# A change to a kernel

A Trainium2 kernel in Tile. Each change is traced through the code before it is run; then its result is given, and at the end why.

## The inputs

From the reference program:

~~~python
kernel_name = 'mk_conv_attn_hybrid_d2_conv_nchw256_7828d5'
~~~

The reference program's inputs, by name, type and shape:

~~~text
x: float32 [8, 256, 32, 32]
L0_conv_w_qkv: float32 [256, 1536]
L0_conv_b_qkv: float32 [1536]
L0_conv_w_out: float32 [512, 256]
L0_conv_b_out: float32 [256]
L1_attn_W: float32 [256, 256]
L1_ffn_router_w: float32 [8, 256]
L1_ffn_w1: float32 [8, 256, 256]
L1_ffn_b1: float32 [8, 256]
L1_ffn_w2: float32 [8, 256, 256]
L1_ffn_b2: float32 [8, 256]
~~~

## The kernel

This version passes the check below.

~~~python
from contextlib import ExitStack, nullcontext
import concourse.bass as bass
import concourse.tile as tile
from concourse import mybir
from concourse.bass import ts
from concourse.masks import make_identity
from concourse._compat import with_exitstack
from concourse.ap import dram_disjoint_views
F32 = mybir.dt.float32
I32 = mybir.dt.int32
AF = mybir.ActivationFunctionType
ALU = mybir.AluOpType
AX = mybir.AxisListType
@with_exitstack
def kernel_body(
    ctx: ExitStack,
    tc: tile.TileContext,
    x: bass.AP,
    w_qkv: bass.AP,
    b_qkv: bass.AP,
    w_out: bass.AP,
    b_out: bass.AP,
    W: bass.AP,
    router_w: bass.AP,
    w1: bass.AP,
    b1: bass.AP,
    w2: bass.AP,
    b2: bass.AP,
    out: bass.AP,
):
    nc = tc.nc
    P = 128
    B, C, S = x.shape
    E, D, FF = w1.shape
    INNER = w_out.shape[0]
    DK = 64
    SCALE = DK ** (-0.5)
    NCC = C // P
    NT = S // P
    NH2 = S // 512
    NPAIR = INNER // P
    NFC = FF // P
    GROUPS = [list(range(B - 1))]
    R = 2
    BR = R * P
    WROW = NCC * FF + NFC * D + NFC + D
    NWB = 3
    NXB = NWB + 1
    dram = ctx.enter_context(tc.tile_pool(name="dram", bufs=1, space=bass.MemoryType.DRAM))
    const = ctx.enter_context(tc.tile_pool(name="const", bufs=1))
    one = ctx.enter_context(tc.tile_pool(name="one", bufs=1))
    two = ctx.enter_context(tc.tile_pool(name="two", bufs=2))
    four = ctx.enter_context(tc.tile_pool(name="four", bufs=4))
    expp = ctx.enter_context(tc.tile_pool(name="expp", bufs=6))
    small = ctx.enter_context(tc.tile_pool(name="small", bufs=6))
    rowp = ctx.enter_context(tc.tile_pool(name="rowp", bufs=3))
    keep = ctx.enter_context(tc.tile_pool(name="keep", bufs=8))
    ps_big = ctx.enter_context(tc.tile_pool(name="ps_big", bufs=3, space=bass.MemoryType.PSUM))
    ps_acc = ctx.enter_context(tc.tile_pool(name="ps_acc", bufs=2, space=bass.MemoryType.PSUM))
    def big(name):
        return ps_big.tile([P, 1024], F32, tag="big", name=name)
    def acc(name):
        return ps_acc.tile([P, 512], F32, tag="acc", name=name)
    scrap = const.tile([P, 512], F32, name="scrap")
    nc.vector.memset(scrap, 0.0)
    ps = acc("ps_idle")
    for _ in range(3):
        nc.tensor.matmul(ps, scrap[:, :P], scrap, start=True, stop=True)
    def load_x(b):
        xT = two.tile([P, NCC, S], F32, tag="xT", name=f"xT_{b}")
        nc.sync.dma_start(xT, x[b].rearrange("(cc p) s -> p cc s", p=P))
        return xT
    wqkv = const.tile([P, NCC, 3, INNER], F32, name="wqkv")
    w_raw = one.tile([P, NCC, 3 * INNER], F32, tag="res", name="w_raw")
    next_x = two.tile([P, NCC, S], F32, tag="xT", name="xT_0")
    for cc in range(NCC):
        nc.sync.dma_start(next_x[:, cc, :], x[0, ts(cc, P), :])
        nc.sync.dma_start(w_raw[:, cc, :], w_qkv[ts(cc, P), :])
    for t in (2, 0, 1):
        for cc in range(NCC):
            copy = nc.scalar.copy if cc == 0 else nc.vector.tensor_copy
            copy(
                wqkv[:, cc, t, :].rearrange("p (h d) -> p h d", d=DK),
                w_raw[:, cc, :].rearrange("p (h t d) -> p h t d", t=3, d=DK)[:, :, t, :],
            )
    b_src = b_qkv.rearrange("(h t d) -> t h d", t=3, d=DK)
    b_rows = two.tile([NPAIR, 2, P], F32, tag="xb", name="b_rows")
    for t in range(2):
        nc.sync.dma_start(
            b_rows[:, t, :].rearrange("g (h d) -> g h d", d=DK),
            b_src[t].rearrange("(g h) d -> g h d", h=2),
        )
    b_v = const.tile([P, INNER], F32, name="b_v")
    nc.sync.dma_start(
        b_v.rearrange("p (h d) -> p h d", d=DK), b_src[2].partition_broadcast(P)
    )
    wo = const.tile([P, NPAIR, C], F32, name="wo")
    nc.sync.dma_start(wo, w_out.rearrange("(g p) c -> p g c", p=P))
    b_o = const.tile([P, C], F32, name="b_o")
    nc.sync.dma_start(b_o, b_out.partition_broadcast(P))
    W_rows = two.tile([P, NCC, D], F32, tag="tr", name="W_rows")
    nc.gpsimd.dma_start(W_rows, W.rearrange("(ec p) d -> p ec d", p=P))
    r_rows = two.tile([E, D], F32, tag="hb", name="r_rows")
    nc.gpsimd.dma_start(r_rows, router_w)
    b1_rows = four.tile([E * NFC, P], F32, tag="vs", name="b1_rows")
    nc.gpsimd.dma_start(b1_rows, b1.rearrange("e (fc p) -> (e fc) p", p=P))
    ident = const.tile([P, P], F32, name="ident")
    make_identity(nc, ident)
    rank = const.tile([P, NT, E], F32, name="rank")
    for e in range(E):
        nc.gpsimd.memset(rank[:, :, e : e + 1], float(E - e))
    e_iota = const.tile([P, E], F32, name="e_iota")
    nc.gpsimd.iota(
        e_iota, [[1, E]], base=0, channel_multiplier=0, allow_small_or_imprecise_dtypes=True
    )
    NBMAX = max(2 * len(g) * S // BR + E - 1 for g in GROUPS)
    b_iota = const.tile([P, NBMAX], F32, name="b_iota")
    nc.gpsimd.iota(
        b_iota, [[1, NBMAX]], base=0, channel_multiplier=0, allow_small_or_imprecise_dtypes=True
    )
    p_iota = const.tile([P, 1], F32, name="p_iota")
    nc.gpsimd.iota(
        p_iota, [[1, 1]], base=0, channel_multiplier=1, allow_small_or_imprecise_dtypes=True
    )
    r_iota = const.tile([P, 1], F32, name="r_iota")
    nc.gpsimd.iota(
        r_iota, [[1, 1]], base=0, channel_multiplier=R, allow_small_or_imprecise_dtypes=True
    )
    ones = const.tile([P, P], F32, name="ones")
    nc.gpsimd.memset(ones, 1.0)
    before = const.tile([P, P], F32, name="before")
    nc.gpsimd.affine_select(
        before,
        ones,
        pattern=[[1, P]],
        base=0,
        channel_multiplier=-1,
        compare_op=ALU.is_gt,
        fill=0.0,
    )
    later = const.tile([P, E, NT], F32, name="later")
    nc.gpsimd.memset(later, 1.0)
    nc.gpsimd.memset(later[:, :, 0:1], 0.0)
    wpack = dram.tile([E * P, WROW], F32, name="wpack")
    wbs = [const.tile([P, WROW], F32, name=f"wb_{i}") for i in range(NWB)]
    ps = acc("ps_bqk")
    for t in range(2):
        nc.tensor.transpose(ps[:, ts(t, NPAIR)], b_rows[:, t, :], ident[:NPAIR, :NPAIR])
    b_qk = const.tile([P, 2, NPAIR], F32, name="b_qk")
    nc.vector.tensor_copy(b_qk.rearrange("p t g -> p (t g)"), ps[:, : 2 * NPAIR])
    b_qks = const.tile([P, 2, NPAIR], F32, name="b_qks")
    nc.vector.tensor_scalar_mul(b_qks[:, 0, :], b_qk[:, 0, :], SCALE)
    nc.vector.tensor_copy(b_qks[:, 1, :], b_qk[:, 1, :])
    ps = acc("ps_W")
    for ec in range(NCC):
        for dc in range(NCC):
            nc.tensor.transpose(
                ps[:, dc * D + ec * P : dc * D + (ec + 1) * P], W_rows[:, ec, ts(dc, P)], ident
            )
    WT = const.tile([P, NCC, D], F32, name="WT")
    nc.vector.tensor_copy(WT.rearrange("p dc e -> p (dc e)"), ps)
    ps = acc("ps_r")
    for dc in range(NCC):
        nc.tensor.transpose(ps[:, ts(dc, E)], r_rows[:, ts(dc, P)], ident[:E, :E])
    NG, GC = 4, P // 4
    rT = const.tile([P, NCC, GC], F32, name="rT")
    nc.vector.memset(rT, 0.0)
    nc.vector.tensor_copy(rT[:, :, :E], ps[:, : NCC * E].rearrange("p (dc e) -> p dc e", e=E))
    ps = acc("ps_b1")
    nc.tensor.transpose(ps[:, : E * NFC], b1_rows, ident[: E * NFC, : E * NFC])
    b1T = const.tile([P, E * NFC], F32, name="b1T")
    nc.vector.tensor_copy(b1T, ps[:, : E * NFC])
    def bcast(t, n):
        return t.unsqueeze(2).to_broadcast([P, NT, n])
    def layer_norm(t, dst, eps, name):
        mv = small.tile([P, NT, 2], F32, tag="mv", name=f"mv_{name}")
        for i in range(NT):
            st = small.tile([P, nc.vector.BN_STATS_DIM], F32, tag="st", name=f"st_{name}_{i}")
            nc.vector.bn_stats(st, t[:, i, :])
            nc.vector.bn_aggr(mv[:, i, :], st)
        rstd = small.tile([P, NT], F32, tag="rstd", name=f"rstd_{name}")
        nc.vector.tensor_scalar_add(rstd, mv[:, :, 1], eps)
        nc.scalar.activation(rstd, rstd, AF.Sqrt)
        nc.vector.reciprocal(rstd, rstd)
        for i in range(NT):
            nc.vector.tensor_scalar(
                dst[:, i, :], t[:, i, :], mv[:, i, 0:1], rstd[:, i : i + 1], ALU.subtract, ALU.mult
            )
    def to_channels(t, dst, name):
        for cc in range(NCC):
            pt = big(f"pt_{name}_{cc}")
            for i in range(NT):
                nc.tensor.transpose(pt[:, ts(i, P)], t[:, i, ts(cc, P)], ident)
            nc.vector.tensor_copy(dst[:, cc, :], pt)
    def prepare():
        zero = wbs[0][:, : 2 * D]
        with tc.issue_after(evicted[0, 0, 1].ins):
            nc.vector.memset(zero, 0.0)
        def fill(group):
            per = E * group.cap // (2 * P)
            return [
                nc.sync.dma_start(
                    group.rows.rearrange("(p c r) d -> p c (r d)", p=P, r=2)[:, c : c + 32],
                    zero.unsqueeze(1).to_broadcast([P, 32, 2 * D]),
                )
                for c in range(0, per, 32)
            ]
        first = fill(groups[0])[0]
        with tc.issue_after(first.ins):
            pack()
    def pack():
        wp = wpack.rearrange("(e p) c -> e p c", p=P)
        for dc in range(NCC):
            nc.sync.dma_start(
                wp[:, :, ts(dc, FF)], w1.rearrange("e (dc p) f -> dc e p f", p=P)[dc]
            )
        at = NCC * FF
        for fc in range(NFC):
            nc.sync.dma_start(
                wp[:, :, at + fc * D : at + (fc + 1) * D],
                w2.rearrange("e (fc p) d -> fc e p d", p=P)[fc],
            )
        at += NFC * D
        nc.sync.dma_start(
            wpack.rearrange("(e p) c -> p e c", p=P)[:, :, at : at + NFC],
            b1T.rearrange("p (e fc) -> p e fc", fc=NFC),
        )
        at += NFC
        for e in range(E):
            nc.sync.dma_start(wp[e, :, at : at + D], b2[e].partition_broadcast(P))
    evicted = {}
    def evict(dst, pq, g, t, scalar):
        scale = SCALE if t == 0 else 1.0
        if scalar:
            return nc.scalar.activation(
                dst, pq, AF.Identity, bias=b_qks[:, t, g : g + 1], scale=scale
            )
        return nc.vector.tensor_scalar(
            dst, pq, b_qk[:, t, g : g + 1], scale, ALU.add, ALU.mult
        )
    def project(b, xT, g, t, scalar=False):
        pq = big(f"pqk_{b}_{g}_{t}")
        dst = two.tile([P, S], F32, tag=f"qk{t}", name=f"qk{t}_{b}_{g}")
        for n in range(NH2):
            for cc in range(NCC):
                mm = nc.tensor.matmul(
                    pq[:, ts(n, 512)],
                    wqkv[:, cc, t, ts(g, P)],
                    xT[:, cc, ts(n, 512)],
                    start=(cc == 0),
                    stop=(cc == NCC - 1),
                )
                if n > 0:
                    tc.declare_no_dep(mm.ins, evicted[b, g, t].ins, reason="the other bank")
            evicted[b, g, t] = evict(dst[:, ts(n, 512)], pq[:, ts(n, 512)], g, t, scalar)
        return dst
    class Begin:
        def __init__(self, b, xT):
            self.b, self.xT = b, xT
            self.v = None
            self.qks = [[]]
            self.todo = list(range(NT))
        def values(self, n, single=False):
            b = self.b
            if self.v is None:
                self.v = one.tile([P, NT, INNER], F32, tag="v", name=f"v_{b}")
            now, self.todo = self.todo[:n], self.todo[n:]
            if single:
                pvs = [acc(f"pv_{b}_{i}") for i in now]
            else:
                pv = big(f"pv_{b}_{now[0]}")
                pvs = [pv[:, ts(at, 512)] for at in range(n)]
            for i, pv in zip(now, pvs):
                for cc in range(NCC):
                    nc.tensor.matmul(
                        pv,
                        self.xT[:, cc, ts(i, P)],
                        wqkv[:, cc, 2, :],
                        start=(cc == 0),
                        stop=(cc == NCC - 1),
                    )
            for i, pv in zip(now, pvs):
                nc.vector.tensor_add(self.v[:, i, :], pv, b_v)
        def project(self, scalar):
            t = len(self.qks[0])
            self.qks[0].append(project(self.b, self.xT, 0, t, scalar))
        def at(self, place):
            if place == "norm 1" or place == "norm 2":
                self.project(True)
            self.values(1)
        def all(self):
            for _ in range(3):
                self.values(2)
            for _ in range(2):
                self.project(False)
        def rest(self):
            assert len(self.todo) == 2
            self.values(2, single=True)
    def nothing(_):
        pass
    def layer0(b, xT, begun, routing):
        v, qks = begun.v, begun.qks
        array = None
        res = one.tile([P, NPAIR, S], F32, tag="res", name=f"res_{b}")
        steps = [(g, j) for g in range(NPAIR) for j in range(NT)]
        LAG = 2
        seconds = {}
        pss, firsts, nmaxes, exps, sums, vss = {}, {}, {}, {}, {}, {}
        po = None
        def score(at, h, n):
            g, j = steps[at]
            q, k = qks[g]
            if n == 0:
                pss[at, h] = big(f"psc_{b}_{g}_{j}_{h}")
            r = slice(h * DK, (h + 1) * DK)
            mm = nc.tensor.matmul(
                pss[at, h][:, ts(n, 512)], k[r, ts(j, P)], q[r, ts(n, 512)], start=True, stop=True
            )
            if n == 1:
                tc.declare_no_dep(mm.ins, firsts.pop((at, h)).ins, reason="the other bank")
        def first_max(at, h):
            g, j = steps[at]
            nmax = small.tile([P, 1], F32, tag="nmax1", name=f"nmax1_{b}_{g}_{j}_{h}")
            firsts[at, h] = nc.vector.tensor_reduce(
                nmax, pss[at, h][:, ts(0, 512)], AX.X, ALU.max, negate=True
            )
            nmaxes[at, h] = nmax
        def soften(at, h):
            g, j = steps[at]
            ps = pss.pop((at, h))
            if h == 0:
                sums[at] = small.tile([P, 2], F32, tag="sums", name=f"sums_{b}_{g}_{j}")
            nmax = small.tile([P, 1], F32, tag="nmax", name=f"nmax_{b}_{g}_{j}_{h}")
            seconds[h] = nc.vector.tensor_scalar(
                scrap,
                ps[:, ts(1, 512)],
                -1.0,
                nmaxes.pop((at, h)),
                ALU.mult,
                ALU.min,
                accum_out=nmax,
            )
            ex = expp.tile([P, 1024], F32, tag="exps", name=f"ex_{b}_{g}_{j}_{h}")
            nc.scalar.activation(
                ex, ps, AF.Exp, bias=nmax, scale=1.0, accum_out=sums[at][:, h : h + 1]
            )
            exps[at, h] = ex
            if h == 1:
                rs = small.tile([P, 2], F32, tag="rs", name=f"rs_{b}_{g}_{j}")
                nc.vector.reciprocal(rs, sums.pop(at))
                vs = four.tile([P, 2, DK], F32, tag="vs", name=f"vs_{b}_{g}_{j}")
                nc.vector.tensor_mul(
                    vs,
                    v[:, j, ts(g, P)].rearrange("p (h d) -> p h d", d=DK),
                    rs.unsqueeze(2).to_broadcast([P, 2, DK]),
                )
                vss[at] = vs
        def gather_values(at):
            nonlocal po
            g, j = steps[at]
            if j == 0:
                po = [acc(f"po_{b}_{g}_{n}") for n in range(NH2)]
            vs = vss.pop(at)
            exs = [exps.pop((at, h)) for h in range(2)]
            for n in range(NH2):
                for h in range(2):
                    mm = nc.tensor.matmul(
                        po[n][h * DK : (h + 1) * DK, :],
                        vs[:, h, :],
                        exs[h][:, ts(n, 512)],
                        start=(j == 0),
                        stop=(j == NT - 1),
                    )
            if j == NT - 1:
                for n in range(NH2):
                    nc.scalar.copy(res[:, g, ts(n, 512)], po[n])
            return mm
        last = len(steps) - 1
        for at in range(last + LAG + 1):
            if at <= last:
                score(at, 0, 0)
            if 0 < at <= last + 1:
                score(at - 1, 1, 1)
                soften(at - 1, 1)
            if at <= last:
                with tc.issue_after(seconds[1].ins) if 1 in seconds else nullcontext():
                    first_max(at, 0)
                score(at, 0, 1)
                score(at, 1, 0)
                soften(at, 0)
                with tc.issue_after(seconds[0].ins):
                    first_max(at, 1)
            if at == 0:
                begun.rest()
                next(routing, None)
            if at >= LAG:
                array = gather_values(at - LAG)
            if at <= last:
                g, j = steps[at]
                if g + 1 < NPAIR and j in (3, 5):
                    if j == 3:
                        qks.append([])
                    qks[g + 1].append(project(b, xT, g + 1, len(qks[g + 1])))
                if array is not None:
                    with tc.issue_after(firsts[at, 1].ins), tc.issue_after(array.ins):
                        next(routing, None)
        for _ in routing:
            pass
        t1 = one.tile([P, NT, C], F32, tag="t1", name=f"t1_{b}")
        n = 1024 // C
        for i in range(0, NT, n):
            pt = big(f"pt_x_{b}_{i}")
            for j in range(n):
                for cc in range(NCC):
                    nc.tensor.transpose(
                        pt[:, j * C + cc * P : j * C + (cc + 1) * P], xT[:, cc, ts(i + j, P)], ident
                    )
            nc.vector.tensor_add(
                t1[:, i : i + n, :],
                pt.rearrange("p (j c) -> p j c", c=C),
                b_o.unsqueeze(1).to_broadcast([P, n, C]),
            )
        for i in range(NT):
            pr = acc(f"pr_{b}_{i}")
            for g in range(NPAIR):
                nc.tensor.matmul(
                    pr[:, :C], res[:, g, ts(i, P)], wo[:, g, :], start=(g == 0), stop=(g == NPAIR - 1)
                )
            nc.vector.tensor_add(t1[:, i, :], pr[:, :C], t1[:, i, :])
        return t1
    def attend(b, t1, fill, step=nothing):
        n1 = one.tile([P, NT, D], F32, tag="n", name=f"n1_{b}")
        layer_norm(t1, n1, 1e-5, f"a{b}")
        fill("norm 1")
        nT = one.tile([P, NCC, S], F32, tag="nT", name=f"nT_{b}")
        to_channels(n1, nT, f"n1_{b}")
        fill("normed 1")
        xa = one.tile([P, NCC, S], F32, tag="xa", name=f"xa_{b}")
        for ec in range(NCC):
            px = big(f"px_{b}_{ec}")
            for dc in range(NCC):
                for n in range(NH2):
                    nc.tensor.matmul(
                        px[:, ts(n, 512)],
                        WT[:, dc, ts(ec, P)],
                        nT[:, dc, ts(n, 512)],
                        start=(dc == 0),
                        stop=(dc == NCC - 1),
                    )
            nc.vector.tensor_copy(xa[:, ec, :], px)
        t2 = t1
        def scores(i):
            psc = big(f"ps1_{b}_{i}")
            for ec in range(NCC):
                for n in range(NH2):
                    nc.tensor.matmul(
                        psc[:, ts(n, 512)],
                        xa[:, ec, ts(i, P)],
                        nT[:, ec, ts(n, 512)],
                        start=(ec == 0),
                        stop=(ec == NCC - 1),
                    )
            nmax = small.tile([P, 1], F32, tag="nmax", name=f"nmax_{b}_{i}")
            nc.vector.tensor_reduce(nmax, psc, AX.X, ALU.max, negate=True)
            ex = expp.tile([P, 1024], F32, tag="exps", name=f"ex1_{b}_{i}")
            ssum = small.tile([P, 1], F32, tag="ssum", name=f"ssum_{b}_{i}")
            nc.scalar.activation(ex, psc, AF.Exp, bias=nmax, scale=1.0, accum_out=ssum)
            return ex, ssum
        def mix(i, ex, ssum):
            if i == NT - 1:
                fill("last weights")
            pt = big(f"pa_{b}_{i}")
            for m in range(NT):
                nc.tensor.transpose(pt[:, ts(m, P)], ex[:, ts(m, P)], ident)
            aT = two.tile([P, S], F32, tag="tr", name=f"aT_{b}_{i}")
            nc.vector.tensor_copy(aT, pt)
            if i == NT - 1:
                fill("last products")
            py = acc(f"py_{b}_{i}")
            for m in range(NT):
                nc.tensor.matmul(
                    py[:, :D], aT[:, ts(m, P)], n1[:, m, :], start=(m == 0), stop=(m == NT - 1)
                )
            rs = small.tile([P, 1], F32, tag="rs1", name=f"rs1_{b}_{i}")
            nc.vector.reciprocal(rs, ssum)
            mixed = nc.vector.scalar_tensor_tensor(
                t2[:, i, :], py[:, :D], rs, t1[:, i, :], ALU.mult, ALU.add
            )
            with tc.issue_after(mixed.ins):
                step(i)
        pending = None
        for i in range(NT):
            now = (i, *scores(i))
            if pending is not None:
                mix(*pending)
            pending = now
        mix(*pending)
        return t2
    def logits(b, nT):
        pl = acc(f"pl_{b}")
        n = S // NG
        for dc in range(NCC):
            for g in range(NG):
                nc.tensor.matmul(
                    pl[ts(g, GC), :n],
                    rT[:, dc, :],
                    nT[:, dc, ts(g, n)],
                    start=(dc == 0),
                    stop=(dc == NCC - 1),
                )
        lT = two.tile([P, n], F32, tag="hb", name=f"lT_{b}")
        nc.scalar.copy(lT, pl[:, :n])
        return lT
    def gates(b, lT):
        def tmp(tag):
            return small.tile([P, NT, E], F32, tag=tag, name=f"{tag}_{b}", bufs=1)
        def col(tag):
            return small.tile([P, NT], F32, tag=tag, name=f"{tag}_{b}", bufs=1)
        n = S // NG
        pt = acc(f"plT_{b}")
        for j in range(n // P):
            nc.tensor.transpose(pt[:, ts(j, P)], lT[:, ts(j, P)], ident)
        l = tmp("g_l")
        nc.vector.tensor_copy(
            l.rearrange("p (g j) e -> p j g e", g=NG),
            pt[:, :n].rearrange("p (j g e) -> p j g e", g=NG, e=GC)[:, :, :, :E],
        )
        yield
        m = col("g_m")
        nc.vector.tensor_reduce(m, l, AX.X, ALU.max)
        p = tmp("g_p")
        nc.vector.tensor_sub(p, l, bcast(m, E))
        nc.scalar.activation(p, p, AF.Exp)
        yield
        z = col("g_z")
        nc.vector.tensor_reduce(z, p, AX.X, ALU.add)
        nc.vector.reciprocal(z, z)
        nc.vector.tensor_mul(p, p, bcast(z, E))
        yield
        def first_of_max(src, tag):
            top, best = col(f"{tag}_top"), col(f"{tag}_best")
            hot = tmp(f"{tag}_hot")
            nc.vector.tensor_reduce(top, src, AX.X, ALU.max)
            nc.vector.tensor_tensor(hot, src, bcast(top, E), ALU.is_equal)
            yield
            nc.vector.tensor_mul(hot, hot, rank)
            nc.vector.tensor_reduce(best, hot, AX.X, ALU.max)
            nc.vector.tensor_tensor(hot, hot, bcast(best, E), ALU.is_equal)
            return top, hot
        top1, hot1 = yield from first_of_max(p, "g_1")
        yield
        rest = tmp("g_rest")
        nc.vector.scalar_tensor_tensor(rest, hot1, -2.0, p, ALU.mult, ALU.add)
        top2, hot2 = yield from first_of_max(rest, "g_2")
        yield
        total = col("g_total")
        nc.vector.tensor_add(total, top1, top2)
        nc.vector.tensor_scalar_max(total, total, 1e-12)
        nc.vector.reciprocal(total, total)
        gate = keep.tile([P, 2, NT], F32, tag="gate", name=f"gate_{b}")
        nc.vector.tensor_mul(gate[:, 0], top1, total)
        nc.vector.tensor_mul(gate[:, 1], top2, total)
        return gate, (hot1, hot2)
    class Group:
        def __init__(self, n, items):
            self.n, self.items = n, items
            self.cap = len(items) * S
            self.nb = 2 * self.cap // BR + E - 1
            self.rows = dram.tile([E * self.cap, D], F32, name=f"rows_{n}")
            self.views = dram_disjoint_views(self.rows, 2 * NT * len(items))
            self.y = dram.tile([self.nb * BR, D], F32, name=f"y_{n}")
            self.sums = [dram.tile([P, NT, D], F32, name=f"sums_{b}") for b in items]
            self.counts = None
            self.kept = {}
    groups = [Group(n, items) for n, items in enumerate(GROUPS)]
    def normed(b, t2, fill):
        n2 = one.tile([P, NT, D], F32, tag="n", name=f"n2_{b}")
        layer_norm(t2, n2, 1e-5, f"f{b}")
        fill("norm 2")
        nT = one.tile([P, NCC, S], F32, tag="nT", name=f"n2T_{b}")
        to_channels(n2, nT, f"n2_{b}")
        nc.gpsimd.tensor_add(t2, t2, n2)
        fill("normed 2")
        l = logits(b, nT)
        return n2, nT, l
    def dispatch(b, n2, l, group):
        gate, hots = yield from gates(b, l)
        yield
        def tmp(tag):
            return small.tile([P, NT, E], F32, tag=tag, name=f"{tag}_{b}", bufs=1)
        both = tmp("d_both")
        nc.vector.tensor_add(both, hots[0], hots[1])
        yield
        yield
        pcn = big(f"pcn_{b}")
        flat = both.rearrange("p i e -> p (i e)")
        nc.tensor.matmul(pcn[:, : NT * E], before, flat, start=True, stop=True)
        nc.tensor.matmul(pcn[:, NT * E : 2 * NT * E], ones, flat, start=True, stop=True)
        cn = small.tile([P, 2, NT, E], F32, tag="d_cn", name=f"d_cn_{b}", bufs=1)
        nc.vector.tensor_copy(cn.rearrange("p t i e -> p (t i e)"), pcn[:, : 2 * NT * E])
        yield
        per = small.tile([P, E, NT], F32, tag="d_per", name=f"d_per_{b}", bufs=1)
        nc.vector.tensor_copy(per, cn[:, 1].rearrange("p i e -> p e i"))
        upto = small.tile([P, E, NT], F32, tag="d_upto", name=f"d_upto_{b}", bufs=1)
        nc.vector.tensor_tensor_scan(
            upto.rearrange("p e i -> p (e i)"),
            later.rearrange("p e i -> p (e i)"),
            per.rearrange("p e i -> p (e i)"),
            0.0,
            ALU.mult,
            ALU.add,
        )
        yield
        rows = tmp("d_rows")
        nc.vector.tensor_sub(rows.rearrange("p i e -> p e i"), upto, per)
        nc.vector.tensor_add(rows, rows, cn[:, 0])
        counts = keep.tile([P, E], F32, tag="counts", name=f"counts_{b}")
        if group.counts is None:
            nc.vector.tensor_copy(counts, upto[:, :, NT - 1])
        else:
            nc.vector.tensor_add(
                rows, rows, group.counts.unsqueeze(1).to_broadcast([P, NT, E])
            )
            nc.vector.tensor_add(counts, group.counts, upto[:, :, NT - 1])
        group.counts = counts
        kept = []
        for k in range(2):
            yield
            hot = hots[k]
            sel = tmp("d_sel")
            nc.vector.tensor_mul(sel, hot, rows)
            row = keep.tile([P, NT], F32, tag=f"row{k}", name=f"row{k}_{b}")
            nc.vector.tensor_reduce(row, sel, AX.X, ALU.add)
            nc.vector.tensor_mul(sel, hot, e_iota.unsqueeze(1).to_broadcast([P, NT, E]))
            exp = keep.tile([P, NT], F32, tag=f"exp{k}", name=f"exp{k}_{b}")
            nc.vector.tensor_reduce(exp, sel, AX.X, ALU.add)
            yield
            to = small.tile([P, NT], F32, tag="d_to", name=f"d_to_{b}_{k}", bufs=2)
            nc.vector.scalar_tensor_tensor(to, exp, float(group.cap), row, ALU.mult, ALU.add)
            at = small.tile([P, NT], I32, tag="d_at", name=f"d_at_{b}_{k}", bufs=2)
            nc.vector.tensor_copy(at, to)
            kept.append((row, exp, at))
        for i in range(NT):
            for k in range(2):
                at = kept[k][2]
                view = group.views[2 * (NT * group.items.index(b) + i) + k]
                nc.gpsimd.indirect_dma_start(
                    out=view[:, :],
                    out_offset=bass.IndirectOffsetOnAxis(ap=at[:, i : i + 1], axis=0),
                    in_=n2[:, i, :],
                    in_offset=None,
                )
        group.kept[b] = gate, [(row, exp) for row, exp, _ in kept]
    def plan(group):
        with tc.issue_after(evicted[B - 1, NPAIR - 1, 1].ins):
            return plan_blocks(group)
    def plan_blocks(group):
        n, nb, cap = group.n, group.nb, group.cap
        counts = group.counts
        steps = cap // BR
        def tmp(tag, shape, dtype=F32):
            return small.tile([P, *shape], dtype, tag=tag, name=f"{tag}_{n}", bufs=1)
        below = tmp("p_below", [E, steps])
        edge = tmp("p_edge", [steps])
        nc.vector.tensor_scalar_mul(edge, b_iota[:, :steps], float(BR))
        nc.vector.tensor_tensor(
            below,
            counts.unsqueeze(2).to_broadcast([P, E, steps]),
            edge.unsqueeze(1).to_broadcast([P, E, steps]),
            ALU.is_gt,
        )
        blocks = tmp("p_blocks", [E])
        nc.vector.tensor_reduce(blocks, below, AX.X, ALU.add)
        ends = tmp("p_ends", [E])
        nc.vector.tensor_tensor_scan(ends, ones[:, :E], blocks, 0.0, ALU.mult, ALU.add)
        first = keep.tile([P, E], F32, tag="first", name=f"first_{n}", bufs=2)
        nc.vector.tensor_sub(first, ends, blocks)
        mine = tmp("p_mine", [nb, E])
        of = b_iota[:, :nb].unsqueeze(2).to_broadcast([P, nb, E])
        nc.vector.tensor_tensor(
            mine, of, ends.unsqueeze(1).to_broadcast([P, nb, E]), ALU.is_ge
        )
        e_of = tmp("p_e", [nb])
        nc.vector.tensor_reduce(e_of, mine, AX.X, ALU.add)
        nc.vector.tensor_scalar_min(e_of, e_of, float(E - 1))
        nc.vector.tensor_tensor(
            mine,
            e_of.unsqueeze(2).to_broadcast([P, nb, E]),
            e_iota.unsqueeze(1).to_broadcast([P, nb, E]),
            ALU.is_equal,
        )
        base = tmp("p_base", [E])
        nc.vector.tensor_scalar(base, first, -float(BR), r_iota, ALU.mult, ALU.add)
        work = tmp("p_work", [nb, E])
        lo, hi = tmp("p_lo", [nb]), tmp("p_hi", [nb])
        nc.vector.tensor_mul(work, mine, base.unsqueeze(1).to_broadcast([P, nb, E]))
        nc.vector.tensor_reduce(lo, work, AX.X, ALU.add)
        nc.vector.scalar_tensor_tensor(lo, b_iota[:, :nb], float(BR), lo, ALU.mult, ALU.add)
        nc.vector.tensor_scalar_min(lo, lo, float(cap - R))
        nc.vector.scalar_tensor_tensor(lo, e_of, float(cap), lo, ALU.mult, ALU.add)
        row_at = keep.tile([P, NBMAX], I32, tag="row_at", name=f"row_at_{n}", bufs=2)
        nc.vector.tensor_copy(row_at[:, :nb], lo)
        nc.vector.tensor_scalar(hi, e_of, float(P), p_iota, ALU.mult, ALU.add)
        same = tmp("p_same", [nb])
        nc.vector.tensor_tensor(
            same[:, NXB:], e_of[:, NXB:], e_of[:, : nb - NXB], ALU.is_equal
        )
        nc.vector.scalar_tensor_tensor(
            hi[:, NXB:], same[:, NXB:], float(E * P), hi[:, NXB:], ALU.mult, ALU.add
        )
        w_at = keep.tile([P, NBMAX], I32, tag="w_at", name=f"w_at_{n}", bufs=2)
        nc.vector.tensor_copy(w_at[:, :nb], hi)
        group.first = first
        return row_at, w_at
    def places(group):
        first = group.first
        for b in group.items:
            gate, kept = group.kept[b]
            ats = []
            for k, (row, exp) in enumerate(kept):
                hot = small.tile([P, NT, E], F32, tag="d_sel", name=f"p_hot_{b}_{k}", bufs=1)
                nc.vector.tensor_tensor(
                    hot,
                    exp.unsqueeze(2).to_broadcast([P, NT, E]),
                    e_iota.unsqueeze(1).to_broadcast([P, NT, E]),
                    ALU.is_equal,
                )
                nc.vector.tensor_mul(
                    hot, hot, first.unsqueeze(1).to_broadcast([P, NT, E])
                )
                to = small.tile([P, NT], F32, tag="d_to", name=f"p_to_{b}_{k}", bufs=2)
                nc.vector.tensor_reduce(to, hot, AX.X, ALU.add)
                nc.vector.scalar_tensor_tensor(to, to, float(BR), row, ALU.mult, ALU.add)
                at = keep.tile([P, NT], I32, tag=f"yat{k}", name=f"yat{k}_{b}")
                nc.vector.tensor_copy(at, to)
                ats.append(at)
            group.kept[b] = gate, ats
    def experts(group):
        n = group.n
        row_at, w_at = plan(group)
        wbs_x = [*wbs, one.tile([P, WROW], F32, tag="v", name="wb_x")]
        def fetch(b):
            wb = wbs_x[b % NXB]
            nc.gpsimd.indirect_dma_start(
                out=wb[:, :],
                out_offset=None,
                in_=wpack[:, :],
                in_offset=bass.IndirectOffsetOnAxis(ap=w_at[:, b : b + 1], axis=0),
                bounds_check=E * P - 1,
                oob_is_err=False,
            )
            xr = rowp.tile([P, R, D], F32, tag="xr", name=f"xr_{n}_{b}")
            nc.gpsimd.indirect_dma_start(
                out=xr.rearrange("p r d -> p (r d)"),
                out_offset=None,
                in_=group.rows[:, :],
                in_offset=bass.IndirectOffsetOnAxis(ap=row_at[:, b : b + 1], axis=0),
            )
            px = big(f"px_{n}_{b}")
            for dc in range(NCC):
                for r in range(R):
                    nc.tensor.transpose(px[:, ts(dc * R + r, P)], xr[:, r, ts(dc, P)], ident)
            xb = two.tile([P, NCC, BR], F32, tag="xb", name=f"xb_{n}_{b}")
            nc.vector.tensor_copy(xb.rearrange("p c t -> p (c t)"), px[:, : NCC * BR])
            return xb
        def hidden(b, xb):
            wb = wbs_x[b % NXB]
            ph = big(f"ph_{n}_{b}")
            for fc in range(NFC):
                for dc in range(NCC):
                    nc.tensor.matmul(
                        ph[:, ts(fc, BR)],
                        wb[:, dc * FF + fc * P : dc * FF + (fc + 1) * P],
                        xb[:, dc, :],
                        start=(dc == 0),
                        stop=(dc == NCC - 1),
                    )
            hT = two.tile([P, NFC, BR], F32, tag=f"qk{b % 2}", name=f"hb_{n}_{b}")
            at = NCC * FF + NFC * D
            for fc in range(NFC):
                nc.scalar.activation(
                    hT[:, fc, :],
                    ph[:, ts(fc, BR)],
                    AF.Gelu,
                    bias=wb[:, at + fc : at + fc + 1],
                    scale=1.0,
                )
            return hT
        def collect(b, hT):
            wb = wbs_x[b % NXB]
            py = acc(f"pe_{n}_{b}")
            at = NCC * FF
            for r in range(R):
                for fc in range(NFC):
                    nc.tensor.matmul(
                        py[:, ts(r, D)],
                        hT[:, fc, ts(r, P)],
                        wb[:, at + fc * D : at + (fc + 1) * D],
                        start=(fc == 0),
                        stop=(fc == NFC - 1),
                    )
            at += NFC * D + NFC
            yb = two.tile([P, R, D], F32, tag="yb", name=f"yb_{n}_{b}")
            added = nc.vector.tensor_add(
                yb,
                py.rearrange("p (r d) -> p r d", d=D),
                wb[:, at : at + D].unsqueeze(1).to_broadcast([P, R, D]),
            )
            nc.sync.dma_start(group.y[ts(b, BR), :].rearrange("(p r) d -> p r d", r=R), yb)
            if b == NXB:
                with tc.issue_after(added.ins):
                    places(group)
        rows, hiddens = {}, {}
        for b in range(group.nb + 2):
            if b - 1 in rows:
                hiddens[b - 1] = hidden(b - 1, rows.pop(b - 1))
            if b < group.nb:
                rows[b] = fetch(b)
            if b - 2 in hiddens:
                collect(b - 2, hiddens.pop(b - 2))
    class Results:
        def __init__(self, group):
            self.group = group
            self.portions = [(b, half) for b in group.items for half in range(2)]
            self.rows = {}
            self.done = 0
            self.total = None
        def gather(self, at):
            b, half = self.portions[at]
            ats = self.group.kept[b][1]
            yk = two.tile([P, NT // 2, 2, D], F32, tag="xT", name=f"yk_{b}_{half}")
            for i in range(NT // 2):
                for k in range(2):
                    block = half * (NT // 2) + i
                    nc.gpsimd.indirect_dma_start(
                        out=yk[:, i, k, :],
                        out_offset=None,
                        in_=self.group.y[:, :],
                        in_offset=bass.IndirectOffsetOnAxis(
                            ap=ats[k][:, block : block + 1], axis=0
                        ),
                    )
            self.rows[at] = yk
        def begin(self):
            for at in range(2):
                self.gather(at)
        def step(self):
            at = self.done
            self.done += 1
            if at % 2 == 0 and at > 0:
                store(self.portions[at - 1][0], self.total, range(NT))
            if at == len(self.portions):
                return
            b, half = self.portions[at]
            gate = self.group.kept[b][0]
            if half == 0:
                self.total = one.tile(
                    [P, NT, D], F32, tag=("v", "res")[at // 2 % 2], name=f"o_{b}"
                )
                nc.sync.dma_start(self.total, self.group.sums[self.group.items.index(b)])
            yk = self.rows.pop(at)
            for i in range(NT // 2):
                block = half * (NT // 2) + i
                for k in range(2):
                    nc.vector.scalar_tensor_tensor(
                        self.total[:, block, :],
                        yk[:, i, k, :],
                        gate[:, k, block : block + 1],
                        self.total[:, block, :],
                        ALU.mult,
                        ALU.add,
                    )
            if at + 2 < len(self.portions):
                self.gather(at + 2)
    def store(b, total, blocks):
        n = len(blocks)
        for cc in range(NCC):
            pt = big(f"pout_{b}_{blocks[0]}_{cc}")
            for at, i in enumerate(blocks):
                nc.tensor.transpose(pt[:, ts(at, P)], total[:, i, ts(cc, P)], ident)
            oT = two.tile([P, S], F32, tag="qk1", name=f"oT_{b}_{blocks[0]}_{cc}")
            nc.scalar.copy(oT[:, : n * P], pt[:, : n * P])
            nc.sync.dma_start(
                out[b, ts(cc, P), blocks[0] * P : (blocks[0] + n) * P], oT[:, : n * P]
            )
    def dense(b, t2, step):
        def weights(e):
            wb = wbs[e % NWB]
            nc.sync.dma_start(
                wb[:, : NCC * FF].rearrange("p (dc f) -> p dc f", f=FF),
                w1[e].rearrange("(dc p) f -> p dc f", p=P),
            )
            nc.sync.dma_start(
                wb[:, NCC * FF : NCC * FF + NFC * D].rearrange("p (fc d) -> p fc d", d=D),
                w2[e].rearrange("(fc p) d -> p fc d", p=P),
            )
        b2_rows = two.tile([E, D], F32, tag="xb", name="b2_rows")
        nc.sync.dma_start(b2_rows, b2)
        for e in range(NWB):
            weights(e)
        _, nT, l = normed(b, t2, nothing)
        routing = gates(b, l)
        while True:
            try:
                next(routing)
            except StopIteration as end:
                gate, hots = end.value
                break
        all_gates = small.tile([P, NT, E], F32, tag="d_both", name=f"all_gates_{b}", bufs=1)
        second = small.tile([P, NT, E], F32, tag="d_rows", name=f"second_{b}", bufs=1)
        nc.vector.tensor_mul(all_gates, hots[0], bcast(gate[:, 0], E))
        nc.vector.tensor_mul(second, hots[1], bcast(gate[:, 1], E))
        nc.vector.tensor_add(all_gates, all_gates, second)
        def biases():
            pg = big(f"pg_{b}")
            for i in range(NT):
                nc.tensor.transpose(pg[:E, ts(i, P)], all_gates[:, i, :], ident)
            gT = two.tile([E, S], F32, tag="tr", name=f"gT_{b}")
            nc.scalar.copy(gT, pg[:E, :])
            for i in range(0, NT, 2):
                pb = acc(f"pb_{b}_{i}")
                for j in range(2):
                    nc.tensor.matmul(
                        pb[:, ts(j, D)], gT[:, ts(i + j, P)], b2_rows, start=True, stop=True
                    )
                nc.vector.tensor_add(
                    t2[:, i : i + 2, :], t2[:, i : i + 2, :], pb.rearrange("p (j d) -> p j d", d=D)
                )
        def hidden(e, n):
            wb = wbs[e % NWB]
            ph = big(f"pdh_{e}_{n}")
            for fc in range(NFC):
                for dc in range(NCC):
                    nc.tensor.matmul(
                        ph[:, ts(fc, 512)],
                        wb[:, dc * FF + fc * P : dc * FF + (fc + 1) * P],
                        nT[:, dc, ts(n, 512)],
                        start=(dc == 0),
                        stop=(dc == NCC - 1),
                    )
            hT = two.tile([P, NFC, 512], F32, tag="qk0", name=f"dh_{e}_{n}")
            for fc in range(NFC):
                nc.scalar.activation(
                    hT[:, fc, :],
                    ph[:, ts(fc, 512)],
                    AF.Gelu,
                    bias=b1T[:, e * NFC + fc : e * NFC + fc + 1],
                    scale=1.0,
                )
            return hT
        def collect(e, n, hT):
            wb = wbs[e % NWB]
            for i in range(0, NT // NH2, 2):
                py = acc(f"pdy_{e}_{n}_{i}")
                for j in range(2):
                    for fc in range(NFC):
                        nc.tensor.matmul(
                            py[:, ts(j, D)],
                            hT[:, fc, ts(i + j, P)],
                            wb[:, NCC * FF + fc * D : NCC * FF + (fc + 1) * D],
                            start=(fc == 0),
                            stop=(fc == NFC - 1),
                        )
                for j in range(2):
                    block = n * (NT // NH2) + i + j
                    added = nc.vector.scalar_tensor_tensor(
                        t2[:, block, :],
                        py[:, ts(j, D)],
                        all_gates[:, block, e : e + 1],
                        t2[:, block, :],
                        ALU.mult,
                        ALU.add,
                    )
            with tc.issue_after(added.ins):
                step(e * NH2 + n)
            if n == NH2 - 1 and e + NWB < E:
                weights(e + NWB)
            if e == E - 1:
                store(b, t2, range(n * (NT // NH2), (n + 1) * (NT // NH2)))
        pending = None
        for at, (e, n) in enumerate((e, n) for e in range(E) for n in range(NH2)):
            now = (e, n, hidden(e, n))
            if at == 1:
                biases()
            if pending is not None:
                collect(*pending)
            pending = now
        collect(*pending)
    begun = Begin(0, next_x)
    begun.all()
    prepare()
    routing = iter(())
    for b in range(B):
        xT = next_x
        if b + 1 < B:
            next_x = load_x(b + 1)
        t1 = layer0(b, xT, begun, routing)
        if b + 1 < B:
            begun = Begin(b + 1, next_x)
            t2 = attend(b, t1, begun.at)
            n2, _, l = normed(b, t2, begun.at)
            nc.sync.dma_start(groups[0].sums[b], t2)
            routing = dispatch(b, n2, l, groups[0])
            continue
        experts(groups[0])
        others = Results(groups[0])
        others.begin()
        early = {1: 1, 2: 1, 3: 1, 5: 1, 6: 1, 7: 1}
        late = {0: 2, 3: 1, 4: 1, 6: 1, 8: 1, 9: 1, 11: 1, 12: 1}
        def step(where, at):
            for _ in range(where.get(at, 0)):
                others.step()
        t2 = attend(b, t1, nothing, lambda i: step(early, i))
        dense(b, t2, lambda i: step(late, i))
        assert others.done > len(others.portions)
_INS = [
    "x",
    "L0_conv_w_qkv",
    "L0_conv_b_qkv",
    "L0_conv_w_out",
    "L0_conv_b_out",
    "L1_attn_W",
    "L1_ffn_router_w",
    "L1_ffn_w1",
    "L1_ffn_b1",
    "L1_ffn_w2",
    "L1_ffn_b2",
]
def kernel(**inputs):
    import numpy as _np
    import concourse.bacc as _bacc
    from concourse.bass_utils import run_bass_kernel_spmd as _run
    nc = _bacc.Bacc("TRN2", target_bir_lowering=False, num_devices=1)
    shape = inputs["x"].shape
    flat = (shape[0], shape[1], shape[2] * shape[3])
    arrays, args = {}, []
    for name in _INS:
        a = _np.ascontiguousarray(inputs[name])
        if name == "x":
            a = a.reshape(flat)
        arrays[f"in_{name}_dram"] = a
        args.append(
            nc.dram_tensor(
                f"in_{name}_dram", a.shape, mybir.dt.from_np(a.dtype), kind="ExternalInput"
            ).ap()
        )
    args.append(nc.dram_tensor("out_0_dram", flat, F32, kind="ExternalOutput").ap())
    with tile.TileContext(nc) as tc:
        kernel_body(tc, *args)
    r = _run(nc, [arrays], core_ids=[0])
    return r.results[0]["out_0_dram"].reshape(shape)
~~~

## The check

Each version is built for the chip and then run in the instruction-level simulator with its race detector on. The run must end, and the outputs must be finite and agree with the reference within bounds. A version can fail by a data race, a semaphore race, a deadlock, NaN or inf, wrong values, a read of memory that it has not written, or a refusal by the build. The simulator fills memory that was never written with NaN and refuses most reads of bytes that still belong to an earlier tile. Tile gives a tile its slot at its first write; tiles of one tag take their slots in the order in which the code first writes them, while other ready work may be reordered; a deadlock over slots is found when the kernel is built.

## Change 1, to the kernel above

~~~diff
--- before.py
+++ after.py
@@ -11,6 +11,7 @@
 AF = mybir.ActivationFunctionType
 ALU = mybir.AluOpType
 AX = mybir.AxisListType
+BEHIND = mybir.DependencyInfo(mybir.DependencyClass.Sync, mybir.DependencyReason.DATA)
 @with_exitstack
 def kernel_body(
     ctx: ExitStack,
@@ -304,7 +305,7 @@
         res = one.tile([P, NPAIR, S], F32, tag="res", name=f"res_{b}")
         steps = [(g, j) for g in range(NPAIR) for j in range(NT)]
         LAG = 2
-        seconds = {}
+        seconds, turned = {}, {}
         pss, firsts, nmaxes, exps, sums, vss = {}, {}, {}, {}, {}, {}
         po = None
         def score(at, h, n):
@@ -313,11 +314,16 @@
             if n == 0:
                 pss[at, h] = big(f"psc_{b}_{g}_{j}_{h}")
             r = slice(h * DK, (h + 1) * DK)
-            mm = nc.tensor.matmul(
-                pss[at, h][:, ts(n, 512)], k[r, ts(j, P)], q[r, ts(n, 512)], start=True, stop=True
-            )
-            if n == 1:
-                tc.declare_no_dep(mm.ins, firsts.pop((at, h)).ins, reason="the other bank")
+            for c in range(2):
+                mm = nc.tensor.matmul(
+                    pss[at, h][ts(c, DK), ts(n, 512)],
+                    k[r, j * P + c * DK : j * P + (c + 1) * DK],
+                    q[r, ts(n, 512)],
+                    start=True,
+                    stop=True,
+                )
+                if n == 1:
+                    tc.declare_no_dep(mm.ins, firsts[at, h].ins, reason="the other bank")
         def first_max(at, h):
             g, j = steps[at]
             nmax = small.tile([P, 1], F32, tag="nmax1", name=f"nmax1_{b}_{g}_{j}_{h}")
@@ -355,22 +361,31 @@
                     rs.unsqueeze(2).to_broadcast([P, 2, DK]),
                 )
                 vss[at] = vs
-        def gather_values(at):
+        def gather_values(at, turn):
             nonlocal po
             g, j = steps[at]
-            if j == 0:
+            if j == 0 and turn == 0:
                 po = [acc(f"po_{b}_{g}_{n}") for n in range(NH2)]
-            vs = vss.pop(at)
-            exs = [exps.pop((at, h)) for h in range(2)]
-            for n in range(NH2):
+            for half in range(2):
+                keys = ts(half, DK)
+                n = (half + turn) % 2
                 for h in range(2):
                     mm = nc.tensor.matmul(
-                        po[n][h * DK : (h + 1) * DK, :],
-                        vs[:, h, :],
-                        exs[h][:, ts(n, 512)],
-                        start=(j == 0),
-                        stop=(j == NT - 1),
-                    )
+                        po[n][ts(h, DK), :],
+                        vss[at][keys, h, :],
+                        exps[at, h][keys, ts(n, 512)],
+                        start=(j == 0 and turn == 0),
+                        stop=(j == NT - 1 and turn == 1),
+                    )
+                    if h == 0 and (j > 0 or turn > 0):
+                        tc.add_manual_dep(mm.ins, turned[1 - half].ins.name, BEHIND)
+                turned[half] = nc.sync.nop()
+                tc.add_manual_dep(turned[half].ins, mm.ins.name, BEHIND)
+            if turn == 0:
+                return mm
+            vss.pop(at)
+            for h in range(2):
+                exps.pop((at, h))
             if j == NT - 1:
                 for n in range(NH2):
                     nc.scalar.copy(res[:, g, ts(n, 512)], po[n])
@@ -382,6 +397,8 @@
             if 0 < at <= last + 1:
                 score(at - 1, 1, 1)
                 soften(at - 1, 1)
+            if at >= LAG:
+                gather_values(at - LAG, 0)
             if at <= last:
                 with tc.issue_after(seconds[1].ins) if 1 in seconds else nullcontext():
                     first_max(at, 0)
@@ -394,7 +411,7 @@
                 begun.rest()
                 next(routing, None)
             if at >= LAG:
-                array = gather_values(at - LAG)
+                array = gather_values(at - LAG, 1)
             if at <= last:
                 g, j = steps[at]
                 if g + 1 < NPAIR and j in (3, 5):
~~~

### Trace

**Step 1. The diff, hunk by hunk.**
- Header: `BEHIND`, a Sync dependency record.
- `layer0`: a dictionary `turned` beside `seconds`.
- `score`: one K=64, M=128 matmul becomes two with M=64, at output partitions 0-63 and 64-127 of one bank of a "big" tile. `firsts` is indexed instead of popped.
- `gather_values`: takes `turn`. Each call contracts 64 keys per matmul, half 0 into `po[turn]` and half 1 into `po[1 - turn]`. It adds `nc.sync.nop()` and manual dependencies, and moves the pops to turn 1.
- Main loop: turn 0 after `soften(at - 1, 1)`, turn 1 where the old call stood.

**Step 2. Score values.** For j=3, c=1 the stationary slice is `k[r, 448:512]`, 64 columns, and the output is partitions 64-127. Before, key 448+i landed on partition 64+i of the `j*P` block; it still does. For c=0, keys 384-447 land on 0-63. Each (c, n) piece is written once with `start=True, stop=True`. Its zero region is two quadrants of that bank, so c=1 does not clear the bits of c=0, and nothing accumulates there anyway.

**Step 3. Score tile positions.** Is any bank written by two row tiles at once? `r` is rows 0-63 for h=0 and 64-127 for h=1, and `pss[at, h]` belongs to one h. Both c pieces share a row tile and differ in column tile. The Trainium skill's PSUM page allows different column tiles in one bank at the same time and forbids it only for different row tiles. When a "big" slot passes from one h to the other, its first write waits for the release, which follows the Exp that reads the whole tile.

**Step 4. `declare_no_dep` and `firsts`.** For n=1 both pieces write columns 512-1023, while `first_max` reads 0-511, one bank lower. Removing the false dependency is sound for each. With `pop` inside the c loop the second trip would have raised a KeyError; the diff indexes instead. `issue_after(firsts[at, 1].ins)` still finds its entry.

**Step 5. Availability for turn 0.** At at=2, turn 0 needs `vss[0]` and `exps[0, 0]`, `exps[0, 1]`. `soften(0, 0)` ran at at=0 and `soften(0, 1)` at at=1, where `vss[0]` is set. Turn 0 pops nothing and turn 1 pops all three. At at=33 (last=31), turn 0 and turn 1 use step 31, whose `soften(31, 1)` ran at at=32. Nothing is missing.

**Step 6. Slots.** Live "exps" before turn 1 of iteration `at`: two of at-2, two of at-1, one of `at`, so five of six. At most three "vs" of four are live. "acc" has two slots, both held by `po` from g's first turn 0 to the copies. At at=10 the turn 0 of g=1 needs both; the old pair's last writes and `nc.scalar.copy` were traced in iteration 9. Those copies need only step 7's matmuls, so the earlier allocation makes no cycle. `begun.rest()` and the first routing piece use acc at at=0, before `po` at at=2.

**Step 7. Sums and flags.** Turn 0: half 0 to `po[0]`, half 1 to `po[1]`. Turn 1: half 0 to `po[1]`, half 1 to `po[0]`. Each bank gets both halves for each h, once. At j=0, turn 0, `start` is true for each (n, h): h=0 clears quadrants 0-1, h=1 clears quadrants 2-3. Every later write has `start=False`. `stop` comes at j=7, turn 1. The sum is complete; only rounding order changes.

**Step 8. Operands.** `vss[at][64:128, h, :]` and `exps[at, h][64:128, ...]` both start at partition 64, and the output starts at 64h. Row and column positions are 0 or 64, 64×64 tiles of the array, and the output is 512 fp32, one bank. Legal.

**Step 9. Two row tiles in one `po` bank.** Queue order is not enough here; the skill's tiling rule demands a real wait, since two row tiles colliding in one bank × quadrant raise an error. Trace j=0:
- Turn 0, half 0 to `po[0]`, nop A0; half 1 to `po[1]`, nop A1. Different banks, no wait needed.
- Turn 1, half 0 to `po[1]`: waits `turned[1]` = A1, the completion of the previous writer of that bank. Then nop B0 replaces `turned[0]`.
- Turn 1, half 1 to `po[0]`: the previous cross writer is turn 0 half 0, yet `turned[0]` is now B0, not A0.

Does B0 cover it? B0 waits for half 0's turn 1 h=1 matmul, which stands later in the TensorE queue. The TensorE page says matmuls complete in program order, so B0 implies the earlier one is done.

For j=1, turn 0 half 0 to `po[0]` waits B1, its last writer. Half 1 to `po[1]` waits the new `turned[0]`, later than B0. The same chain holds up to j=7.

**Step 10. The h=1 matmuls carry no manual edge.** Could the scheduler place one before its waiting h=0 sibling and so let it enter the bank early? Both write the same bank of the same `po[n]`. Tile's same-bank tracking gives two TensorE instructions queue order, so h=1 stays behind h=0, and the h=0 wait blocks the queue for both. This rests on that tracking covering disjoint partitions, which the bank-level wording supports.

**Step 11. The nops.** A sequencer increment fires without waiting for the same engine's earlier work; is that the unsafe pattern? Here the nop sits on Sync and first waits on a semaphore attached to the matmul itself, so its own increment follows that completion. The unsafe form is a nop on the producing engine with no wait for the matmul or drain before it. The direction agrees in both calls: the first argument depends on the named one, otherwise `turned` and its matmul would contradict the loop.

**Step 12. Deadlock through Sync.** The nops share a queue with `load_x` and the `sums` stores. Each nop depends on a traced matmul, and each matmul on an earlier nop; every edge points backward in trace order. A DMA that waits ahead of a nop only delays it, provided the schedule is topological.

**Step 13. New groups and readers.** At g=1, j=0, turn 0 there is no manual wait, but both tiles take slots released after the scalar copies. Those copies wait for the last TensorE write, and in-order completion covers the earlier ones. `array` receives turn 1's last `mm`, so the routing's `issue_after` is intact.

**Step 14. Weighing.** No certain fault was found. The riskiest new access is turn 1 half 1 writing `po[0]` after half 0 wrote it from another row tile. `tc.add_manual_dep(mm.ins, turned[1 - half].ins.name, BEHIND)` closes it, since `turned[0]` marks a later matmul. If anything fails, a bank conflict through a reordered or unguarded h=1 matmul is likeliest. The forecast is a pass.

Verdict before the run: it passes the check (chance of passing: 75 in 100).

### Result

The version passed the check.

## Why change 1 passed

A near version failed with a data race:

~~~text
PsumBankConflict: PSUM bank conflict (core 0): PE WRITE(po_0_0_1_316) and the earlier PE WRITE(po_0_0_1_316) both use PSUM bank 6, partitions 0-31, and nothing orders them: the earlier instruction is PE instruction #57 and engine PE is only synchronized with PE instructions through #50. PSUM collision: two Tensor Engine matmuls from different row tiles (stationary operands at SBUF partitions 64 and 0, tiling mode 64x64) write the same PSUM bank quadrant (partitions 0-63 and 0-63) without ordering. The PE array runs different row tiles of one tiling mode concurrently; on trn2 this is NRT error 1004 (PSUM_COLLISION) at 4 or more fp32 columns per matmul and silently wrong sums at 1-2 columns.
[cut]
~~~

From that version to this one:

~~~diff
--- before.py
+++ after.py
@@ -12,4 +12,5 @@
 ALU = mybir.AluOpType
 AX = mybir.AxisListType
+BEHIND = mybir.DependencyInfo(mybir.DependencyClass.Sync, mybir.DependencyReason.DATA)
 @with_exitstack
 def kernel_body(
@@ -305,5 +306,5 @@
         steps = [(g, j) for g in range(NPAIR) for j in range(NT)]
         LAG = 2
-        seconds = {}
+        seconds, turned = {}, {}
         pss, firsts, nmaxes, exps, sums, vss = {}, {}, {}, {}, {}, {}
         po = None
@@ -377,4 +378,8 @@
                         stop=(j == NT - 1 and turn == 1),
                     )
+                    if h == 0 and (j > 0 or turn > 0):
+                        tc.add_manual_dep(mm.ins, turned[1 - half].ins.name, BEHIND)
+                turned[half] = nc.sync.nop()
+                tc.add_manual_dep(turned[half].ins, mm.ins.name, BEHIND)
             if turn == 0:
                 return mm
~~~

The easiest place to break is one `po` bank written from two row tiles. Half 0 contracts keys at SBUF partitions 0-63 and half 1 keys at 64-127, and with `n = (half + turn) % 2` each bank gets both. The skill's PSUM page says queue order between TensorE writes is not enough across row tiles there.

The kept line is `tc.add_manual_dep(mm.ins, turned[1 - half].ins.name, BEHIND)`. The halves run 0, 1, 0, 1, so `turned[1 - half]` is always the nop of the group just before. That nop waits for its group's last matmul, and matmuls complete in program order. Only the two groups at j=0, turn 0 have no manual wait: they write different banks, and from g=1 on both tiles take slots released after the scalar copies.

The near version lacks `BEHIND`, `turned`, the nops and both edges. Its message names `po_0_0_1_316`, bank 6, partitions 0-31, stationary operands at partitions 64 and 0, the earlier write being PE #57 with PE synchronized only through #50. The likely pair is turn 0, half 1, h=0 into `po[1]`, then turn 1, half 0, h=0 into it. Here the second waits on the first group's nop.

In `score`, both pieces share row range `r`, so they differ only in column tile. A run on a chip: not run.

The trace in hindsight. The forecast was right. Step 9 decided it: it found the cross-row writes and followed the nop chain, including the overwritten `turned[0]`. One statement is false: step 12, "each matmul on an earlier nop". Only h=0 matmuls with `j > 0 or turn > 0` get that edge; h=1 matmuls and the whole of j=0, turn 0 get none. The backward direction of the edges still holds. Step 10 rested on how Tile keeps an h=1 matmul behind its h=0 sibling on other partitions of the bank. The pass shows no harmful reordering in this build, without proving the general behaviour. Step 11, on the nops, and step 12's conclusion that the Sync queue does not deadlock are borne out in the simulator.

To carry over. When a contraction is split over SBUF partition ranges that accumulate into one PSUM bank and quadrant, list the row tile of each write and check that every change of row tile within one tiling mode waits on a completion covering the previous writer or follows an explicit drain, since TensorE queue order does not suffice.
